# A change to a kernel

A Trainium2 kernel in Tile for eight cores. Each change is traced through the code before it is run; then its result is given, and at the end why.

## The reference

~~~python
import numpy as np
import jax
import jax.numpy as jnp
def _softmax(x, axis=-1):
    return jax.nn.softmax(x, axis=axis)
def _gelu(x):
    return jax.nn.gelu(x, approximate=True)
def _silu(x):
    return jax.nn.silu(x)
def _sigmoid(x):
    return jax.nn.sigmoid(x)
def _layernorm(x, axis=-1, eps=1e-05):
    m = jnp.mean(x, axis=axis, keepdims=True)
    v = jnp.var(x, axis=axis, keepdims=True)
    return (x - m) / jnp.sqrt(v + eps)
def _scatter_add(tgt, idx, src, axis=0):
    return tgt.at[idx].add(src)
def _segment_sum(src, seg, n):
    return jax.ops.segment_sum(src, seg, n)
kernel_name = 'mk_xattn_seq_d1_seqx_r4_71632c'
def setup_float32(seed: int=0):
    np.random.seed(seed)
    _w = jnp.asarray
    def _rec_inputs():
        import jax
        import jax.numpy as jnp
        _rk = jax.random.key(0)
        x = -0.0002928 + 1 * jax.random.normal(jax.random.fold_in(_rk, 1), (8, 512, 256), jnp.float32)
        _lenS = 512 - jax.random.randint(jax.random.fold_in(_rk, 7), (8,), 0, max(1, 512 // 4) + 1, jnp.int32)
        _lenS2 = 512 - jax.random.randint(jax.random.fold_in(_rk, 8), (8,), 0, max(1, 512 // 4) + 1, jnp.int32)
        _ctx_1024P = jax.random.normal(jax.random.fold_in(_rk, 11), (8, 16, 256), jnp.float32)
        _ctx_1024c = jax.random.dirichlet(jax.random.fold_in(_rk, 511), 0.3 * jnp.ones((16,), jnp.float32), (8, 512))
        _ctx_1024t = jnp.einsum('bsk,bkd->bsd', _ctx_1024c, _ctx_1024P)
        _ctx_1024t = _ctx_1024t * jax.lax.rsqrt(jnp.mean(jnp.square(_ctx_1024t)) + 1e-12) * 0.953939
        ctx_1024 = -1.39393e-06 + 0.999914 * (_ctx_1024t + 0.3 * jax.random.normal(jax.random.fold_in(_rk, 611), (8, 512, 256), jnp.float32))
        return (x, ctx_1024)
    x, ctx_1024 = _rec_inputs()
    def _L0_xattn_setup():
        import jax, jax.numpy as jnp
        import numpy as np
        D_MODEL = 256
        N_HEADS = 16
        D_K = D_MODEL // N_HEADS
        D_FF = 1024
        B, S = (2, 512)
        LN_EPS = 1e-05
        NEG_INF = -1e+30
        def layer_norm(x, g, b):
            mu = jnp.mean(x, axis=-1, keepdims=True)
            var = jnp.mean(jnp.square(x - mu), axis=-1, keepdims=True)
            return (x - mu) * jax.lax.rsqrt(var + LN_EPS) * g + b
        key = jax.random.key(0)
        ks = jax.random.split(key, 16)
        sd = 0.02
        inp = {'query': jax.random.normal(ks[0], (B, S, D_MODEL), jnp.float32), 'key': jax.random.normal(ks[1], (B, S, D_MODEL), jnp.float32), 'values': jax.random.normal(ks[2], (B, S, D_MODEL), jnp.float32), 'Wq': jax.random.normal(ks[3], (D_MODEL, D_MODEL), jnp.float32) * sd, 'bq': jnp.zeros((D_MODEL,), jnp.float32), 'Wk': jax.random.normal(ks[4], (D_MODEL, D_MODEL), jnp.float32) * sd, 'bk': jnp.zeros((D_MODEL,), jnp.float32), 'Wv': jax.random.normal(ks[5], (D_MODEL, D_MODEL), jnp.float32) * sd, 'bv': jnp.zeros((D_MODEL,), jnp.float32), 'Wo': jax.random.normal(ks[6], (D_MODEL, D_MODEL), jnp.float32) * sd, 'bo': jnp.zeros((D_MODEL,), jnp.float32), 'ln1_g': jnp.ones((D_MODEL,), jnp.float32), 'ln1_b': jnp.zeros((D_MODEL,), jnp.float32), 'W1': jax.random.normal(ks[7], (D_MODEL, D_FF), jnp.float32) * sd, 'b1': jnp.zeros((D_FF,), jnp.float32), 'W2': jax.random.normal(ks[8], (D_FF, D_MODEL), jnp.float32) * sd, 'b2': jnp.zeros((D_MODEL,), jnp.float32), 'ln2_g': jnp.ones((D_MODEL,), jnp.float32), 'ln2_b': jnp.zeros((D_MODEL,), jnp.float32), 'mask': 0}
        return inp
    _L0_xattn_all = _L0_xattn_setup()
    _L0_xattn_in = {k: v for k, v in _L0_xattn_all.items() if k in ('Wq', 'bq', 'Wk', 'bk', 'Wv', 'bv', 'Wo', 'bo', 'ln1_g', 'ln1_b', 'W1', 'b1', 'W2', 'b2', 'ln2_g', 'ln2_b')}
    del _L0_xattn_all
    return {'x': x, 'ctx_1024': ctx_1024, 'L0_xattn_Wq': _L0_xattn_in['Wq'], 'L0_xattn_bq': _L0_xattn_in['bq'], 'L0_xattn_Wk': _L0_xattn_in['Wk'], 'L0_xattn_bk': _L0_xattn_in['bk'], 'L0_xattn_Wv': _L0_xattn_in['Wv'], 'L0_xattn_bv': _L0_xattn_in['bv'], 'L0_xattn_Wo': _L0_xattn_in['Wo'], 'L0_xattn_bo': _L0_xattn_in['bo'], 'L0_xattn_ln1_g': _L0_xattn_in['ln1_g'], 'L0_xattn_ln1_b': _L0_xattn_in['ln1_b'], 'L0_xattn_W1': _L0_xattn_in['W1'], 'L0_xattn_b1': _L0_xattn_in['b1'], 'L0_xattn_W2': _L0_xattn_in['W2'], 'L0_xattn_b2': _L0_xattn_in['b2'], 'L0_xattn_ln2_g': _L0_xattn_in['ln2_g'], 'L0_xattn_ln2_b': _L0_xattn_in['ln2_b']}
def reference_float32(x, ctx_1024, L0_xattn_Wq, L0_xattn_bq, L0_xattn_Wk, L0_xattn_bk, L0_xattn_Wv, L0_xattn_bv, L0_xattn_Wo, L0_xattn_bo, L0_xattn_ln1_g, L0_xattn_ln1_b, L0_xattn_W1, L0_xattn_b1, L0_xattn_W2, L0_xattn_b2, L0_xattn_ln2_g, L0_xattn_ln2_b):
    import jax
    import jax.numpy as jnp
    def _L0_xattn_ref(query, key, values, Wq, bq, Wk, bk, Wv, bv, Wo, bo, ln1_g, ln1_b, W1, b1, W2, b2, ln2_g, ln2_b, mask):
        import jax, jax.numpy as jnp
        import numpy as np
        D_MODEL = 256
        N_HEADS = 16
        D_K = D_MODEL // N_HEADS
        D_FF = 1024
        B, S = (2, 512)
        LN_EPS = 1e-05
        NEG_INF = -1e+30
        def layer_norm(x, g, b):
            mu = jnp.mean(x, axis=-1, keepdims=True)
            var = jnp.mean(jnp.square(x - mu), axis=-1, keepdims=True)
            return (x - mu) * jax.lax.rsqrt(var + LN_EPS) * g + b
        b, s, d = query.shape
        q = (query @ Wq + bq).reshape(b, s, N_HEADS, D_K).transpose(0, 2, 1, 3)
        k = (key @ Wk + bk).reshape(b, s, N_HEADS, D_K).transpose(0, 2, 1, 3)
        v = (values @ Wv + bv).reshape(b, s, N_HEADS, D_K).transpose(0, 2, 1, 3)
        scores = jnp.einsum('bhqd,bhkd->bhqk', q, k) / jnp.sqrt(jnp.float32(D_K))
        i = jnp.arange(s)[:, None]
        j = jnp.arange(s)[None, :]
        allowed = j < i + mask
        scores = jnp.where(allowed, scores, NEG_INF)
        attn = jax.nn.softmax(scores, axis=-1)
        if mask == 0:
            attn = attn.at[:, :, 0, :].set(0.0)
        ctx = jnp.einsum('bhqk,bhkd->bhqd', attn, v)
        ctx = ctx.transpose(0, 2, 1, 3).reshape(b, s, d)
        attn_out = ctx @ Wo + bo
        x = layer_norm(query + attn_out, ln1_g, ln1_b)
        ffn = jax.nn.relu(x @ W1 + b1) @ W2 + b2
        out = layer_norm(x + ffn, ln2_g, ln2_b)
        return out
    x = _L0_xattn_ref(x, ctx_1024, ctx_1024, L0_xattn_Wq, L0_xattn_bq, L0_xattn_Wk, L0_xattn_bk, L0_xattn_Wv, L0_xattn_bv, L0_xattn_Wo, L0_xattn_bo, L0_xattn_ln1_g, L0_xattn_ln1_b, L0_xattn_W1, L0_xattn_b1, L0_xattn_W2, L0_xattn_b2, L0_xattn_ln2_g, L0_xattn_ln2_b, 0)
    return x
_drawn_inputs = setup_float32
def setup_float32(seed=0):
    import zlib
    import numpy as np
    out = dict(_drawn_inputs(seed))
    spreads = {'L0_xattn_bq': (0.0, 0.8),
     'L0_xattn_bk': (0.0, 0.8),
     'L0_xattn_bv': (0.0, 0.1),
     'L0_xattn_bo': (0.0, 0.1),
     'L0_xattn_ln1_g': (1.0, 0.2),
     'L0_xattn_ln1_b': (0.0, 0.1),
     'L0_xattn_b1': (0.0, 0.1),
     'L0_xattn_b2': (0.0, 0.1),
     'L0_xattn_ln2_g': (1.0, 0.2),
     'L0_xattn_ln2_b': (0.0, 0.1)}
    factors = {'L0_xattn_Wq': 8.0, 'L0_xattn_Wk': 8.0}
    for name, (base, spread) in spreads.items():
        noise = np.random.default_rng([zlib.crc32(name.encode()), seed]).standard_normal(out[name].shape)
        drawn = base * np.exp(spread * noise) if base else spread * noise
        out[name] = jnp.asarray(drawn.astype(out[name].dtype))
    for name, factor in factors.items():
        out[name] = (out[name] * factor).astype(out[name].dtype)
    return out
def setup_inputs():
    return {k: jnp.asarray(v).astype(jnp.bfloat16) for k, v in setup_float32(0).items()}
def reference(**inputs):
    out = reference_float32(**{k: v.astype(jnp.float32) for k, v in inputs.items()})
    return jax.tree.map(lambda v: v.astype(jnp.bfloat16), out)
~~~

## The kernel

This version passes the check below.

~~~python
import contextlib
import concourse.bass as bass
import concourse.tile as tile
from concourse import mybir
from concourse.masks import make_identity
from concourse.replica_groups import get_cc_xor_peer_info
F32 = mybir.dt.float32
BF16 = mybir.dt.bfloat16
I32 = mybir.dt.int32
ACT = mybir.ActivationFunctionType
ALU = mybir.AluOpType
ET = mybir.EngineType
S, D, H, DK, FF = 512, 256, 16, 16, 1024
QT = 4
GROUP = [list(range(8))]
N_ARMS = 128
def input_shard_spec():
    b8 = (("core_a", "core_b", "hbm"), None, None)
    return {"x": b8, "ctx_1024": b8}
def kernel(tc, ins, outs):
    nc = tc.nc
    out = outs[0]
    W = {k[len("L0_xattn_"):]: v for k, v in ins.items() if k.startswith("L0_")}
    x, ctx = ins["x"], ins["ctx_1024"]
    with (
        tc.sbuf_pool(name="const", bufs=1) as cp,
        tc.sbuf_pool(name="probs", bufs=8) as pp,
        tc.sbuf_pool(name="work", bufs=2) as wp,
        tc.psum_pool(name="ps_s", bufs=2) as ps_s,
        tc.psum_pool(name="ps_pv", bufs=1) as ps_pv,
        tc.psum_pool(name="ps_m", bufs=3) as ps_m,
    ):
        rows_fed = [0]
        def mm(out_, lhsT, rhs, **kw):
            rows_fed[0] += rhs.free_size() * lhsT.shape[0] // 128
            return nc.tensor.matmul(out_, lhsT, rhs, **kw)
        def tp(out_, in_, idn):
            rows_fed[0] += in_.shape[0]
            return nc.tensor.transpose(out_, in_, idn)
        def const(shape, dt, name):
            return cp.tile(shape, dt, name=name)
        stack = contextlib.ExitStack()
        stack.enter_context(tc.manual_schedule(engines={ET.PE, ET.Activation, ET.Pool, ET.DVE}))
        wq = const([128, 2, D], BF16, "wq")
        wk = const([128, 2, D], BF16, "wk")
        wv = const([128, 2, D], BF16, "wv")
        wo = const([128, 2, D], BF16, "wo")
        w1 = const([128, 2, FF], BF16, "w1")
        w2 = const([128, 8, D], BF16, "w2")
        cT = const([128, 2, S], BF16, "cT")
        xT = const([128, 2, S], BF16, "xT")
        cols_r = const([16, 128], BF16, "cols_r")
        brow = const([128, D], BF16, "brow")
        bvb = const([128, D], BF16, "bvb")
        gb2 = const([128, 2 * D], BF16, "gb2")
        warm = const([128, 512], BF16, "warm")
        nc.vector.memset(warm[:], 0.0)
        nc.vector.memset(brow[:], 0.0)
        ident = const([128, 128], BF16, "ident")
        def kp(w):
            return w[:, :].rearrange("(k p) n -> p k n", p=128)
        def load_all(eng, dst, n):
            eng.dma_start(out=dst, in_=W[n][:].partition_broadcast(128))
        x0 = const([128, D], BF16, "x0")
        cols_at = {}
        def load_cols_r(eng, n, k):
            at = cols_at[n] = sum(w for _, w in cols_at.values()), k
            eng.dma_start(out=cols_r[at[0]:at[0] + k, :], in_=W[n][:].rearrange("(k p) -> k p", p=128))
        nc.sync.dma_start_transpose(out=cT[:, :, 0:128], in_=ctx[0, 0:128, :])
        nc.scalar.dma_start(out=x0[:], in_=x[0, 0:128, :])
        nc.scalar.dma_start(out=wk[:], in_=kp(W["Wk"]))
        nc.gpsimd.dma_start(out=wq[:], in_=kp(W["Wq"]))
        make_identity(nc, ident[:])
        pidx = const([128, 1], I32, "pidx")
        nc.gpsimd.iota(pidx[:], pattern=[[0, 1]], base=0, channel_multiplier=1)
        nc.gpsimd.dma_start(out=brow[0:1, :], in_=W["bq"][:].rearrange("(o n) -> o n", o=1))
        nc.gpsimd.dma_start(out=wv[:], in_=kp(W["Wv"]))
        load_all(nc.gpsimd, bvb[:], "bv")
        for src, dst in ((ctx, cT), (x, xT)):
            nc.sync.dma_start_transpose(out=dst[:, :, 128:], in_=src[0, 128:, :])
        for n, k in (("b1", 8), ("b2", 2)):
            load_cols_r(nc.sync, n, k)
        nc.sync.dma_start(out=wo[:], in_=kp(W["Wo"]))
        nc.sync.dma_start(out=w1[:], in_=kp(W["W1"]))
        nc.sync.dma_start(out=w2[:], in_=kp(W["W2"]))
        load_all(nc.sync, gb2[:, 0:D], "ln2_g")
        load_all(nc.sync, gb2[:, D:], "ln2_b")
        warm_o = const([128, 1], F32, "warm_o")
        nc.scalar.activation(warm_o[:], warm[:, 0:1], ACT.Exp)
        for n, k in (("bo", 2), ("ln1_g", 2), ("ln1_b", 2)):
            load_cols_r(nc.scalar, n, k)
        orow = const([128, 256], BF16, "orow")
        nc.vector.memset(orow[:], 0.0)
        nc.vector.memset(orow[0:1, :], 1.0)
        nc.vector.tensor_single_scalar(pidx[:], pidx[:], 16, op=ALU.bitwise_and)
        m_odd = const([128, 1], F32, "m_odd")
        m_even = const([128, 1], F32, "m_even")
        nc.vector.tensor_scalar(m_odd[:], pidx[:], 0.0, None, op0=ALU.is_gt)
        nc.vector.tensor_scalar(m_even[:], pidx[:], 0.0, None, op0=ALU.is_equal)
        first = const([128, 128], BF16, "first")
        nc.vector.memset(first[:], 0.0)
        nc.vector.memset(first[0:1, 0:1], 1.0)
        lrow = const([128, H, DK + 1], BF16, "lrow")
        nc.vector.memset(lrow[:], 0.0)
        nc.vector.memset(lrow[:, :, DK:DK + 1], 1.0)
        v_aug = const([128, QT, H, DK + 1], BF16, "v_aug")
        nc.vector.memset(v_aug[:, :, :, DK:DK + 1], 1.0)
        neghalf = const([128, 1], F32, "neghalf")
        nc.vector.memset(neghalf[:], -0.5)
        xbT = const([128, 2, S], BF16, "xbT")
        kT = const([128, 2, 2, S], BF16, "kT")
        qT = const([128, 2, S], BF16, "qT")
        cols = const([128, 16], F32, "cols")
        b1f = const([128, 8], BF16, "b1f")
        nb1 = const([128, 8], F32, "nb1")
        cc_b = const([128, 2], BF16, "cc_b")
        crow = const([128, D], BF16, "crow")
        nc.vector.memset(crow[:], 0.0)
        b2_c, bo_c, g1_c, b1_c = (cols[:, 8 + 2 * i:10 + 2 * i] for i in range(4))
        o_sb = const([128, QT, D], BF16, "o_sb")
        gath = const([128, QT, 7, D], BF16, "gath")
        def layer_norm_stats(y, copy):
            st = wp.tile([128, 6], F32, tag="st", name="st")
            nc.vector.bn_stats(st[:], y)
            mv = wp.tile([128, 2], F32, tag="mv", name="mv")
            if copy is not None:
                nc.vector.tensor_copy(copy, y)
            nc.vector.bn_aggr(mv[:], st[:])
            ve = wp.tile([128, 1], F32, tag="ve", name="ve")
            nc.gpsimd.tensor_scalar(ve[:], mv[:, 1:2], 1e-5, None, op0=ALU.add)
            rs = wp.tile([128, 1], F32, tag="rs", name="rs")
            nc.gpsimd.tensor_tensor(rs[:], ve[:], neghalf[:], op=ALU.pow)
            return mv[:, 0:1], rs[:]
        halves = [
            (qt, kb, half)
            for qt in range(QT)
            for kb in [qt, *range(qt)]
            for half in range(2)
        ]
        sc_t, p_t, pv_t, masks = {}, {}, {}, {}
        def scores(i):
            qt, kb, half = halves[i]
            qs = slice(qt * 128, (qt + 1) * 128)
            sc = ps_s.tile([128, 2, 4, 128], F32, tag="s", name="sc")
            for te in range(4):
                for j in range(2):
                    g = half * 2 + j
                    r = slice(32 * g, 32 * g + 32)
                    mm(
                        sc[:, j, te, :],
                        kT[r, te % 2, te // 2, kb * 128:(kb + 1) * 128],
                        qT[r, te // 2, qs],
                        start=True, stop=True,
                    )
            sc_t[i] = sc
        def probs(i):
            qt, kb, half = halves[i]
            p = pp.tile([128, 2, 4, 128], BF16, tag="p", name="p")
            nc.scalar.activation(p[:], sc_t.pop(i)[:], ACT.Exp, scale=0.25)
            p_t[i] = p
        def mask(i):
            qt, kb, half = halves[i]
            if kb == qt:
                pf = p_t[i][:].rearrange("p a b q -> p (a b) q")
                masks[i] = nc.gpsimd.affine_select(
                    out=pf, in_=pf, compare_op=ALU.is_gt, fill=0.0, base=0,
                    pattern=[[0, 8], [1, 128]], channel_multiplier=-1,
                )
        ready = sorted(range(len(halves)), key=lambda i: (halves[i][0], i + (3 if halves[i][0] == halves[i][1] else 1), i))
        ready_at = {i: i + (3 if halves[i][0] == halves[i][1] else 1) for i in ready}
        def values(i):
            qt, kb, half = halves[i]
            if qt not in pv_t:
                pv_t[qt] = ps_pv.tile([128, H, DK + 1], F32, tag="pv", name="pv")
                mm(pv_t[qt][:], (first if qt == 0 else warm[:, 0:128])[:], lrow[:], start=True, stop=False)
            pv, p = pv_t[qt], p_t.pop(i)
            last = i == [r for r in ready if halves[r][0] == qt][-1]
            for j in range(2):
                for te in range(4):
                    h = (te // 2) * 8 + 2 * (half * 2 + j) + te % 2
                    mm(
                        pv[:, h, :], p[:, j, te, :], v_aug[:, kb, h, :],
                        start=False, stop=last and j == 1 and te == 3,
                    )
            return last
        def tail(qt):
            last_qt = qt == QT - 1
            qs = slice(qt * 128, (qt + 1) * 128)
            pv = pv_t.pop(qt)
            rec = wp.tile([128, H, 1], F32, tag="rec", name="rec")
            nc.vector.reciprocal(rec[:], pv[:, :, DK:DK + 1])
            cx = wp.tile([128, H, DK], BF16, tag="cx", name="cx")
            nc.vector.tensor_tensor(cx[:], pv[:, :, 0:DK], rec[:].to_broadcast([128, H, DK]), op=ALU.mult)
            yield
            pt = ps_m.tile([128, 2, 128], BF16, tag="m", name="ptc")
            cxf = cx[:].rearrange("p h d -> p (h d)")
            for k in range(2):
                tp(pt[:, k, :], cxf[:, k * 128:(k + 1) * 128], ident[:])
            cxT = wp.tile([128, 2, 128], BF16, tag="cxT", name="cxT")
            nc.vector.tensor_copy(cxT[:], pt[:])
            yield
            y = ps_m.tile([128, D], F32, tag="m", name="y")
            for k in range(2):
                mm(y[:, k * 128:(k + 1) * 128], xbT[:, k, qs], ident[:], start=k == 0, stop=False)
            for k in range(2):
                mm(y[:], cxT[:, k, :], wo[:, k, :], start=False, stop=k == 1)
            y_sb = wp.tile([128, D], BF16, tag="y_sb", name="y_sb")
            mu, rs = layer_norm_stats(y[:], y_sb[:])
            yield
            yield
            xh = wp.tile([128, D], BF16, tag="xh", name="xh")
            nc.vector.tensor_scalar(xh[:], y_sb[:], mu, rs, op0=ALU.subtract, op1=ALU.mult)
            yield
            pt2 = ps_m.tile([128, 2, 128], BF16, tag="m", name="pt2")
            for k in range(2):
                tp(pt2[:, k, :], xh[:, k * 128:(k + 1) * 128], ident[:])
            x1T = wp.tile([128, 2, 128], BF16, tag="x1T", name="x1T")
            for k in range(2):
                nc.vector.tensor_scalar(x1T[:, k, :], pt2[:, k, :], g1_c[:, k:k + 1], b1_c[:, k:k + 1], op0=ALU.mult, op1=ALU.add)
            yield
            hT = wp.tile([128, 8, 128], BF16, tag="hT", name="hT")
            for half in range(2):
                ph = ps_m.tile([128, 4, 128], F32, tag="m", name="ph")
                for f4 in range(4):
                    f = half * 4 + f4
                    for k in range(2):
                        mm(ph[:, f4, :], w1[:, k, f * 128:(f + 1) * 128], x1T[:, k, :], start=k == 0, stop=k == 1)
                nc.vector.tensor_tensor(
                    hT[:, half * 4:half * 4 + 4, :], ph[:],
                    nb1[:, half * 4:half * 4 + 4].unsqueeze(2).to_broadcast([128, 4, 128]), op=ALU.max,
                )
                yield
            z = ps_m.tile([128, D], F32, tag="m", name="z")
            mm(z[:], orow[:, 0:128], crow[:], start=True, stop=False)
            for k in range(2):
                mm(z[:, k * 128:(k + 1) * 128], x1T[:, k, :], ident[:], start=False, stop=False)
            for f in range(8):
                mm(z[:], hT[:, f, :], w2[:, f, :], start=False, stop=f == 7)
                if f == 3:
                    yield
            t1 = wp.tile([128, D], BF16, tag="t1", name="t1")
            if last_qt:
                mu2, rs2 = layer_norm_stats(z[:], None)
                nc.vector.scalar_tensor_tensor(t1[:], z[:], mu2, gb2[:, 0:D], op0=ALU.subtract, op1=ALU.mult)
                nc.vector.scalar_tensor_tensor(o_sb[:, qt, :], t1[:], rs2, gb2[:, D:], op0=ALU.mult, op1=ALU.add)
                return
            z_sb = wp.tile([128, D], BF16, tag="z_sb", name="z_sb")
            mu2, rs2 = layer_norm_stats(z[:], z_sb[:])
            yield
            yield
            nc.vector.tensor_scalar(t1[:], z_sb[:], mu2, rs2, op0=ALU.subtract, op1=ALU.mult)
            t2 = wp.tile([128, D], BF16, tag="t2", name="t2")
            nc.gpsimd.tensor_tensor(t2[:], t1[:], gb2[:, 0:D], op=ALU.mult)
            nc.gpsimd.tensor_tensor(o_sb[:, qt, :], t2[:], gb2[:, D:], op=ALU.add)
        def send(cc, slot, q0, q1):
            n = q1 - q0
            for arm in tc.SwitchCoreId([ET.Pool, ET.SP, ET.Activation], n=N_ARMS):
                rank = arm.logical % 8
                if rank:
                    to = get_cc_xor_peer_info(arm.logical, rank, node_id_4=arm.node_id_4)
                    for q in range(q0, q1):
                        cc.remote_dma(
                            gath[:, q, rank - 1, :], o_sb[:, q, :], remote_sem=cc.sems[slot],
                            pid=to.peer_pid, routing_id=to.peer_routing_id, dma_engine_mask=to.peer_dma_mask,
                        )
                else:
                    cc.wait_entry_barrier(synchronizes=[])
                    inc = sum(
                        get_cc_xor_peer_info(arm.logical + r, r, node_id_4=arm.node_id_4).peer_dma_mask.bit_count()
                        for r in range(1, 8)
                    )
                    for q in range(q0, q1):
                        nc.sync.dma_start(out=out[0, q * 128:(q + 1) * 128, :], in_=o_sb[:, q, :])
                    cc.wait_inc(cc.sems[slot], inc * n, acquire=[gath[:, q0:q1, :, :]])
                    for q in range(q0, q1):
                        nc.sync.dma_start(
                            out=out[1:8, q * 128:(q + 1) * 128, :].rearrange("r p d -> p r d"), in_=gath[:, q, :, :])
        with stack:
            def dummy(n):
                wps = ps_m.tile([128, 512], F32, tag="m", name="wps")
                for _ in range(n):
                    mm(wps[:], warm[:, 0:128], warm[:], start=True, stop=True)
            def kq_proj(tile_):
                ks = slice(tile_ * 128, (tile_ + 1) * 128)
                if tile_ == 0:
                    px = ps_m.tile([128, 2, 128], BF16, tag="m", name="px")
                    for k in range(2):
                        tp(px[:, k, :], x0[:, k * 128:(k + 1) * 128], ident[:])
                    nc.vector.tensor_copy(xT[:, :, 0:128], px[:])
                pk = ps_m.tile([128, 2, 128], F32, tag="m", name="pk")
                for t in range(2):
                    for k in range(2):
                        mm(pk[:, t, :], wk[:, k, t * 128:(t + 1) * 128], cT[:, k, ks], start=k == 0, stop=k == 1)
                if tile_ == 0:
                    nc.vector.tensor_scalar(kT[:, 0, :, ks], pk[:], m_even[:], None, op0=ALU.mult)
                    nc.scalar.mul(kT[:, 1, :, ks], pk[:], m_odd[:])
                else:
                    kU = wp.tile([128, 2, 128], BF16, tag="kU", name="kU")
                    nc.vector.tensor_copy(kU[:], pk[:])
                    nc.vector.tensor_scalar(kT[:, 0, :, ks], kU[:], m_even[:], None, op0=ALU.mult)
                    nc.vector.tensor_scalar(kT[:, 1, :, ks], kU[:], m_odd[:], None, op0=ALU.mult)
                pq = ps_m.tile([128, 2, 128], F32, tag="m", name="pq")
                for t in range(2):
                    for k in range(2):
                        mm(pq[:, t, :], wq[:, k, t * 128:(t + 1) * 128], xT[:, k, ks], start=k == 0, stop=False)
                    mm(pq[:, t, :], brow[:, t * 128:(t + 1) * 128], orow[:, 0:128], start=False, stop=True)
                nc.vector.tensor_copy(qT[:, :, ks], pq[:])
            def v_proj(kb):
                pv = ps_m.tile([128, D], F32, tag="m", name="pvp")
                for k in range(2):
                    mm(pv[:], cT[:, k, kb * 128:(kb + 1) * 128], wv[:, k, :], start=k == 0, stop=k == 1)
                nc.vector.tensor_tensor(
                    v_aug[:, kb, :, 0:DK], pv[:].rearrange("p (h d) -> p h d", h=H),
                    bvb[:].rearrange("p (h d) -> p h d", h=H), op=ALU.add)
            def load_cols():
                pc = ps_m.tile([128, 16], BF16, tag="m", name="pc")
                tp(pc[:], cols_r[:], ident[0:16, 0:16])
                nc.vector.tensor_copy(cols[:], pc[:])
                nc.vector.tensor_copy(b1f[:], pc[:, 0:8])
                nc.vector.tensor_scalar(nb1[:], pc[:, 0:8], -1.0, None, op0=ALU.mult)
                for k in range(2):
                    nc.vector.tensor_scalar(xbT[:, k, :], xT[:, k, :], bo_c[:, k:k + 1], None, op0=ALU.add)
            def fold_b1():
                pc2 = ps_m.tile([128, 2], F32, tag="m", name="pc2")
                for k in range(2):
                    for f in range(8):
                        mm(pc2[:, k:k + 1], w2[:, f, k * 128:(k + 1) * 128], b1f[:, f:f + 1], start=f == 0, stop=f == 7)
                nc.vector.tensor_tensor(cc_b[:], pc2[:], b2_c, op=ALU.add)
            def fold_row():
                pr = ps_m.tile([128, D], F32, tag="m", name="pr")
                for k in range(2):
                    mm(pr[:, k * 128:(k + 1) * 128], cc_b[:, k:k + 1].to_broadcast([128, 128]), ident[:], start=True, stop=True)
                nc.vector.tensor_copy(crow[0:1, :], pr[0:1, :])
            dummy(6)
            kq_proj(0)
            dummy(1)
            scores(0)
            kq_proj(1)
            scores(1)
            extra = {
                0: lambda: (v_proj(0), dummy(1)), 1: lambda: (load_cols(), dummy(1)), 2: lambda: kq_proj(2), 3: lambda: v_proj(1),
                8: lambda: kq_proj(3), 9: lambda: v_proj(2),
                11: fold_b1, 12: fold_row, 13: lambda: v_proj(3),
            }
            tails = []
            pending = list(ready)
            opens_at = {0: 0}
            def slot(i):
                if i < len(halves):
                    probs(i)
                if i:
                    mask(i - 1)
                if 0 < i < len(halves) - 1:
                    scores(i + 1)
                if i in extra:
                    extra[i]()
                n = 0
                while pending and max(ready_at[pending[0]], opens_at.get(halves[pending[0]][0], 99)) <= i and (n < 2 or i == len(halves)):
                    q = pending.pop(0)
                    n += 1
                    if values(q) and halves[q][0] < QT - 1:
                        tails.append(tail(halves[q][0]))
                        opens_at[halves[q][0] + 1] = i + 2
                for t in tails[:]:
                    if next(t, "end") == "end":
                        tails.remove(t)
            for i in range(14):
                slot(i)
        tc.hold_ready_signals(GROUP, behind=masks[12].ins)
        with tc.collective(replica_groups=GROUP, shared_outs=[gath[:]], sems=2) as cc:
            with tc.manual_schedule(engines={ET.PE, ET.Activation, ET.Pool, ET.DVE}):
                for i in range(14, len(halves) + 1):
                    slot(i)
                while tails:
                    for t in tails[:]:
                        if next(t, "end") == "end":
                            tails.remove(t)
            send(cc, 0, 0, 3)
            with tc.manual_schedule(engines={ET.PE, ET.Activation, ET.Pool, ET.DVE}):
                for _ in tail(3):
                    pass
            send(cc, 1, 3, 4)
~~~

## The check

Each version is built for the chip and then run in the instruction-level simulator with its race detector on. The run must end, and the outputs must be finite and agree with the reference within bounds. A version can fail by a data race, a semaphore race, a deadlock, NaN or inf, wrong values, a read of memory that it has not written, or a refusal by the build. The simulator fills memory that was never written with NaN and refuses most reads of bytes that still belong to an earlier tile. Tile gives a tile its slot at its first write; tiles of one tag take their slots in the order in which the code first writes them, while other ready work may be reordered; a deadlock over slots is found when the kernel is built.

## Change 1, to the kernel above

~~~diff
--- before.py
+++ after.py
@@ -339,8 +339,7 @@
             scores(1)
             extra = {
                 0: lambda: (v_proj(0), dummy(1)), 1: lambda: (load_cols(), dummy(1)), 2: lambda: kq_proj(2), 3: lambda: v_proj(1),
-                8: lambda: kq_proj(3), 9: lambda: v_proj(2),
-                11: fold_b1, 12: fold_row, 13: lambda: v_proj(3),
+                4: lambda: v_proj(2), 8: lambda: kq_proj(3), 10: lambda: v_proj(3), 11: fold_b1, 13: fold_row,
             }
             tails = []
             pending = list(ready)
~~~

### Trace

1. The diff edits only the dict `extra`.
   - `v_proj(2)` moves from slot 9 to slot 4 (psum tag "m", `v_aug[:, 2]`).
   - `kq_proj(3)` stays at slot 8.
   - `v_proj(3)` moves from slot 13 to slot 10 (tag "m", `v_aug[:, 3]`).
   - `fold_b1` stays at slot 11 (`cc_b`).
   - `fold_row` moves from slot 12 to slot 13 (tag "m", writes `crow[0:1, :]`).
   - No shape, tag or semaphore changes.

2. `halves` by hand: qt 0 is i = 0, 1. qt 1 is 2, 3 (kb 1) and 4, 5 (kb 0). qt 2 is 6, 7 (kb 2), 8, 9 (kb 0) and 10, 11 (kb 1). qt 3 is 12, 13 (kb 3), then 14 to 19. Diagonal halves have `ready_at` i + 3, the others i + 1.

3. `v_proj(2)` at slot 4: are its inputs there? It reads `cT[:, k, 256:384]`, `wv` and `bvb`. The `cT` columns from 128 on come from the `nc.sync.dma_start_transpose` loop, traced before the slots and already read by `kq_proj(1)`; `wv` and `bvb` are loaded earlier and were read by `v_proj(0)`. The first consumer is `values(6)`, at slot 9 (`ready_at` 9). The producer now comes earlier, so this move closes.

4. `v_proj(3)` at slot 10: it reads `cT` columns 384 to 511 from the same transpose. The consumers are `values(12)` and `values(13)`, ready at 15 and 16. Its write is to kb 3 of `v_aug`, disjoint from the kb 0 to 2 slices that `values` reads meanwhile. No hazard here.

5. `scores(12)` is issued in slot 11 and needs `kT` and `qT` of tile 3. `kq_proj(3)` stays at slot 8, before it.

6. `fold_row` at slot 13: does any reader of `crow` come before it? The reader is in `tail`: `mm(z[:], orow[:, 0:128], crow[:], start=True, stop=False)`. The slot in which tail(0) reaches it must be counted.
   - Slot 3: pending[0] is 0, ready 3, so `values(0)` runs.
   - Slot 4: `values(1)` is the last of qt 0 and returns true; `tails.append(tail(0))` follows, and the loop at the foot of the same slot advances it once.

7. Steps of tail(0), one per slot:
   - slot 4: `rec`, `cx`
   - slot 5: `ptc`, `cxT`
   - slot 6: `y` and its statistics
   - slot 7: the empty double yield
   - slot 8: `xh`
   - slot 9: `pt2`, `x1T`
   - slot 10: `hT` half 0
   - slot 11: `hT` half 1
   - slot 12: `z`, starting with the `crow` matmul, up to f == 3
   - slot 13: the rest of `z`.

   So tail(0) reads `crow` in slot 12.

8. Inside `slot`, `extra[i]()` runs before the tails. With `fold_row` at slot 12, the write was traced just ahead of that read. With it at 13, the read is traced one slot ahead of the write. What does it then read? `nc.vector.memset(crow[:], 0.0)` has written the whole tile, so the read is finite and legal: row 0 is zero.

9. Could Tile still put the copy first? PE and DVE are in `manual_schedule`, and dependencies follow traced order: the copy into `crow[0:1, :]` is a write after tail(0)'s read, so it waits for that matmul. The order is fixed, so there is no race and the zeros are certain.

10. Effect: `z` for qt 0 lacks `cc_b` = b2 + W2ᵀb1. `hT` holds max(pre, -b1), so the missing b1 part is restored only through `crow`. b2 has spread 0.1, and W2ᵀb1 has about sqrt(1024) · 0.02 · 0.1 = 0.064, together near 0.12 per feature. The sum that LN2 normalises is near unit size. The constant varies by feature, so LN2's mean subtraction does not remove it. Output rows 0 to 127 of every batch are off by about a tenth, far above bf16 rounding.

11. Later tails: qt 1 takes halves 2, 4 in slot 6 and 3, 5 in slot 7, so tail(1) starts in slot 7 and reaches `z` in slot 15, after `fold_row`. Tails 2 and 3 are later still. Only qt 0 is damaged.

12. Slots of tag "m" (3): does the new order deadlock? `z` of tail(0) stays open from slot 12 into 13. Between its halves come one tile of tail(1) and `pr`, each released after a DVE read traced before `z` needs more. Two slots remain for them. In slot 10, `pvp` is released by its add before `ph` needs more. No cycle.

13. Weighing: the moves of `v_proj` are sound, and the build, races and semaphores show nothing. The delayed `fold_row` makes tail(0) add a zero row on every schedule. The forecast is finite but wrong values in the first 128 rows of each batch; what is left open is only the width of the bounds, which is not printed.

Verdict before the run: it gives wrong values (chance of passing: 5 in 100).

### Result

The version gave wrong values.

~~~text
AssertionError: relative error 4.986933e-02 > 2e-2
assert 0.04986932500271447 < 0.02
~~~

## Trying a fix

Steps 6 to 10 found it: `fold_row` at slot 13 comes after tail(0) reads `crow` in slot 12. About 0.12 missing in a quarter of the rows is roughly 0.06 overall, in line with 4.986933e-02 against the bound 2e-2.

~~~diff
--- before.py
+++ after.py
@@ -340,5 +340,5 @@
             extra = {
                 0: lambda: (v_proj(0), dummy(1)), 1: lambda: (load_cols(), dummy(1)), 2: lambda: kq_proj(2), 3: lambda: v_proj(1),
-                4: lambda: v_proj(2), 8: lambda: kq_proj(3), 10: lambda: v_proj(3), 11: fold_b1, 13: fold_row,
+                4: lambda: v_proj(2), 8: lambda: kq_proj(3), 10: lambda: v_proj(3), 11: fold_b1, 12: fold_row,
             }
             tails = []
~~~

In slot 12 `extra` runs before the tails, so the copy into `crow[0:1, :]` precedes the first `z` matmul, and `cc_b` is ready from slot 11. Both `v_proj` moves stay. The order of tag "m" tiles changes only by `pr` moving ahead of `z`, as in the passing kernel, and `pr` is released by its copy. Little risk remains. Chance of passing: 96 in 100.

The patched version passed the check.

The pass confirms that restoring slot 12 for `fold_row` cures the fault; nothing was run on a chip. Only the delay to slot 13 is given up, and both `v_proj` moves stay. Calling `fold_row` after `fold_b1` in slot 11 would also precede the read.

## Why change 1 failed

The rule is the traced order of the code: a read gets the last write traced before it, and a later write is ordered behind that read. Before the change, `12: fold_row` protected the read of `crow`, because `slot` calls `extra[i]()` before the loop over `tails`. A chip would be harmed too, since the matmul order and the zeros are fixed by the code.

The trace in hindsight. The forecast was right. Steps 7 and 8 decided it: counting the yields puts the `crow` matmul of `tail(0)` in slot 12, and the passing run with `fold_row` back in that slot bears the count out. Step 9's exclusion of a race and step 11's slot 15 for `tail(1)` also hold.

Step 10 estimated the size instead of computing it; near 0.12 per feature over one quarter of the rows is consistent with the reported error. The bound that step 13 left open is now known to be 2e-2. Wrong values from a program that ran to the end also bear out step 12's finding of no slot cycle.

To carry over. When work is moved between numbered slots of a software pipeline, count the yields of each generator to the slot where it first reads the moved result, and check whether the write is still traced first; a buffer cleared beforehand makes the fault finite and silent.
